# A change to a kernel

A Trainium2 kernel in raw Bass. Each change is traced through the code before it is run; then its result is given, and at the end why.

## The inputs

From the reference program:

~~~python
kernel_name = 'mk_sandwich_d1_jaxref_r4_3d54b5'
_drawn_inputs = setup_inputs
def setup_inputs(seed: int=0):
    np.random.seed(seed)
    _w = jnp.asarray
    def _L0_attn_setup():
        import jax, jax.numpy as jnp
        import numpy as np
        D_M = 256
        D_K = 256
        D_V = 256
        key = jax.random.key(seed)
        k1, k2, k3 = jax.random.split(key, 3)
        t = jax.random.normal(k1, (4, 512, D_M), dtype=jnp.float32)
        W_qkv = jax.random.normal(k2, (2 * D_K + D_V, D_M), dtype=jnp.float32) * (1.0 / np.sqrt(D_M))
        b_qkv = jax.random.normal(k3, (2 * D_K + D_V,), dtype=jnp.float32) * 0.01
        return {'t': t, 'W_qkv': W_qkv, 'b_qkv': b_qkv}
    _L0_attn_in = _L0_attn_setup()
    def _L0_ffn_setup():
        import jax, jax.numpy as jnp
        import numpy as np
        DIM = 256
        HIDDEN = 768
        SCALE = 1.0 / 127.0
        def _dequant(w_int, dtype):
            return w_int.astype(dtype) * jnp.asarray(SCALE, dtype)
        key = jax.random.key(seed)
        k_x, k_g, k_u, k_d = jax.random.split(key, 4)
        x = jax.random.normal(k_x, (4, 512, DIM), dtype=jnp.float32)
        w_gate = jax.random.randint(k_g, (HIDDEN, DIM), -127, 128, dtype=jnp.int32)
        w_up = jax.random.randint(k_u, (HIDDEN, DIM), -127, 128, dtype=jnp.int32)
        w_down = jax.random.randint(k_d, (DIM, HIDDEN), -127, 128, dtype=jnp.int32)
        return {'x': x, 'w_gate': w_gate, 'w_up': w_up, 'w_down': w_down}
    _L0_ffn_in = _L0_ffn_setup()
    _d = {'L0_attn_t': _L0_attn_in['t'], 'L0_attn_W_qkv': _L0_attn_in['W_qkv'], 'L0_attn_b_qkv': _L0_attn_in['b_qkv'], 'L0_ffn_w_gate': _L0_ffn_in['w_gate'], 'L0_ffn_w_up': _L0_ffn_in['w_up'], 'L0_ffn_w_down': _L0_ffn_in['w_down']}
    _x0 = _d['L0_attn_t']
    _d['L0_attn_t'] = jax.random.normal(jax.random.fold_in(jax.random.key(seed), 1), (16, 1024, 256), dtype=_x0.dtype)
    del _x0
    return _d
def setup_inputs(seed=0):
    import zlib
    import numpy as np
    out = dict(_drawn_inputs(seed))
    spreads = {}
    factors = {}
    for name, (base, spread) in spreads.items():
        noise = np.random.default_rng([zlib.crc32(name.encode()), seed]).standard_normal(out[name].shape)
        drawn = base * np.exp(spread * noise) if base else spread * noise
        out[name] = jnp.asarray(drawn.astype(out[name].dtype))
    for name, factor in factors.items():
        out[name] = (out[name] * factor).astype(out[name].dtype)
    return out
~~~

## The kernel

This version passes the check below. Parts that the changes do not touch are left out, as marked.

~~~python
# ... lines 1 to 11 stand in the diff
        self.count = {}
    def put(self, engine, fn, waits=(), sig=None, step=1):
        got = None
        if sig is not None:
            self.count[sig] = self.count.get(sig, 0) + step
            got = (sig, self.count[sig])
        self.ops[engine].append((fn, [w for w in waits if w is not None], sig, step))
        return got
    def play(self, engine, handle, sems, part, seen, *args):
        for fn, waits, sig, step in part:
            for name, value in waits:
                if seen.get(name, 0) < value:
                    handle.wait_ge(sems[name], value)
                    seen[name] = value
            inst = fn(handle, *args)
            if sig is not None:
# ... lines 28 to 34 stand in the diff
    AX = mybir.AxisListType
    ctx = ExitStack()
    with ctx:
        def sb(name, shape, dt=f32):
            return ctx.enter_context(nc.sbuf_tensor(name, shape, dt))
# ... lines 40 to 63 stand in the diff
        bvb = sb("bvb", [128, D])
        one1 = sb("one1", [1, 128])
        ones = sb("ones", [128, 1])
        mhalf = sb("mhalf", [128, NT])
# ... lines 68 to 73 stand in the diff
        st4, mv4, rs4 = sb("st4", [128, 4, 6]), sb("mv4", [128, 4, 2]), sb("rs4", [128, 4])
        nmx = sb("nmx", [128, 4])
        rsum = sb("rsum", [128, 8])
        rinv = sb("rinv", [128, 8])
        SB = [pb("S0", [128, 1024]), pb("S1", [128, 1024])]
        TB = [pb("T0", [128, 512]), pb("T1", [128, 512])]
        OB = [pb("O0", [128, 512]), pb("O1", [128, 512])]
        q = Queues()
        put = q.put
        sfree = [(), ()]
        tfree = [(), ()]
        ofree = [(), ()]
        tturn = [0]
        def tbank():
# ... lines 88 to 104 stand in the diff
            terms = []
            for sh, sl, mh, ml in pairs:
                terms += [(sh, mh), (sh, ml), (sl, mh)]
            for i, (s, m) in enumerate(terms):
                last = pe.matmul(out, s, m, start=(start and i == 0), stop=(stop and i == len(terms) - 1))
            return last
        wq_s = X[1][:, 0:6, :]
        stage = [gs[:, 0:4, :], gs[:, 4:6, :], ft[:, :, :], hf[:, 0, :].rearrange("p (c d) -> p c d", d=D)]
        d_t = [yt[:, 0:3, :].rearrange("p a b -> p (a b)"), yn[:, 0:3, :].rearrange("p a b -> p (a b)")]
        l_w = put("act", lambda e: e.dma_start(wq_s, wqkv_d.rearrange("(c p) d -> p c d", p=128)), (), "d_wqkv", 16)
        l_b = put("act", lambda e: e.dma_start(b1[:, :], b_d.rearrange("(a n) -> a n", a=1)), (), "d_bias", 16)
        loads = {}
        def load_x(b, after=()):
            loads[b] = put("sp", lambda e: e.dma_start(X[b % 2][:, :, :], x_d[b, :, :].rearrange("(p t) d -> p t d", t=NT)),
                           after, f"d_x{b % 2}", 16)
        halves = [put("sp", lambda e, h=h: e.dma_start(
            X[0][:, 4 * h:4 * h + 4, :], x_d[0, :, :].rearrange("(p t) d -> p t d", t=NT)[:, 4 * h:4 * h + 4, :]), (), f"d_x0{'ab'[h]}", 16)
            for h in range(2)]
        for w, (dram, name) in enumerate(((wg_d, "d_g"), (wu_d, "d_u"))):
            for n, (c0, c1) in enumerate(((0, 4), (4, 6))):
                l = put("sp", lambda e, w=w, n=n, c0=c0, c1=c1, dram=dram: e.dma_start(
                    stage[2 * w + n].bitcast(i32), dram[c0 * 128:c1 * 128, :].rearrange("(c p) d -> p c d", p=128)), (), name, 16)
            if w == 0:
                l_g = l
        l_u = l
        for i in range(2):
            l_d = put("sp", lambda e, i=i: e.dma_start(d_t[i].bitcast(i32), wd_d[i * 128:(i + 1) * 128, :]), (), "d_d", 16)
        c_id = put("pool", lambda e: e.memset(ident[:, :], 0.0), (), "p_const")
        c_id = put("pool", lambda e: e.affine_select(out=ident[:, :], in_=ident[:, :], compare_op=ALU.not_equal,
                                                     fill=1.0, base=0, pattern=[[-1, 128]], channel_multiplier=1),
                   [c_id], "p_const")
        c_on = put("pool", lambda e: e.memset(ones[:, :], 1.0), (), "p_const")
        c_on = put("pool", lambda e: e.memset(one1[:, :], 1.0), (), "p_const")
        c_on = put("pool", lambda e: e.memset(mhalf[:, :], -0.5), (), "p_const")
        last = {}
        def norm_stats(srcs, st, mv, ts, waits, after):
            got = [put("dve", lambda e, s=s, t=t: e.bn_stats(st[:, t, :], s), w, "v_st") for s, t, w in zip(srcs, ts, waits)]
# ... lines 142 to 149 stand in the diff
            X_ = X[b % 2]
            for t0, t1 in parts:
# ... lines 152 to 158 stand in the diff
            X_ = X[b % 2]
            for t in range(NT):
                last[f"xn{t}"] = put("dve", lambda e, t=t: e.tensor_scalar(
                    xn[:, t, :], X_[:, t, :], scalar1=mv1[:, t, 0:1], scalar2=rs1[:, t:t + 1],
                    op0=ALU.subtract, op1=ALU.mult), [last[f"rs1_{t}"], last.get(f"xl{t}"), last.get("xT_pe")], "v_xn")
# ... lines 164 to 179 stand in the diff
                                                  start=True, stop=True), [l_b, c_on], "t_w")
        v0 = put("dve", lambda e: e.tensor_copy(bq[:, :], pb_[:, 0:2]), [m], "v_w")
        for dj in range(2):
# ... lines 183 to 196 stand in the diff
            else:
                k, ps, free = None, *bank
            n = len(blocks)
            m = put("pe", lambda e, **_: [
                e.transpose(ps[:, j * 128:(j + 1) * 128], blk, ident[:, :]) for j, blk in enumerate(blocks)][-1],
                    [*ready, *free], "t_tr")
# ... lines 203 to 209 stand in the diff
        V_ok = []
# ... lines 211 to 224 stand in the diff
                [xn[:, t + j, d * 128:(d + 1) * 128] for d in range(2) for j in range(2)],
                xTh[:, :, t * 128:(t + 2) * 128], xTl[:, :, t * 128:(t + 2) * 128],
                [last[f"xn{t + 1}"], c_id], [last.get("S")], bank)
        def zproj(b, g):
            for dj in range(2):
                k = tbank()
                m = put("pe", lambda e, k=k, dj=dj, **_: mm3(e, TB[k][:, :], [
# ... lines 232 to 240 stand in the diff
            k, col = i % 2, i * 128
            m = None
            for half in range(2):
                m = put("pe", lambda e, half=half, **_: mm3(e, SB[k][:, half * 512:(half + 1) * 512], [
                    (zTh[:, dj, col:col + 128], zTl[:, dj, col:col + 128],
                     xTh[:, dj, half * 512:(half + 1) * 512], xTl[:, dj, half * 512:(half + 1) * 512]) for dj in range(2)]),
# ... lines 247 to 260 stand in the diff
            last[f"exp{c}"] = e_
            last[f"e{i}"] = e_
        def ptrans(b, g, t):
            i = 4 * g + t
            pbuf = i % 3
            for half in range(2):
                m, ok = transposed([P[:, pbuf, (4 * half + j) * 128:(4 * half + j + 1) * 128] for j in range(4)],
                                   PTh[:, 4 * half:4 * half + 4, t * 128:(t + 1) * 128],
                                   PTl[:, 4 * half:4 * half + 4, t * 128:(t + 1) * 128],
                                   [last[f"e{i}"]], [last.get("PV"), last.get("DN")])
                last[f"PTok{half}"] = ok
            last[f"PT{pbuf}"] = m
        def pv(b, g, between=None):
            last[f"rinv{g}"] = put("dve", lambda e: e.reciprocal(rinv[:, 4 * g:4 * g + 4], rsum[:, 4 * g:4 * g + 4]),
                                   [last[f"e{4 * g + 3}"], last.get(f"Y{g}")], "v_rinv")
            for dh in range(2):
                for q0 in range(0, NT, 4):
                    if between:
                        between(2 * dh + q0 // 4)
                    m = put("pe", lambda e, dh=dh, q0=q0, **_: mm3(e, OB[dh][:, :], [
                        (xh[:, kt, dh * 128:(dh + 1) * 128], xl[:, kt, dh * 128:(dh + 1) * 128],
                         PTh[:, kt, :], PTl[:, kt, :]) for kt in range(q0, q0 + 4)], q0 == 0, q0 == 4),
                            [*last[f"PTok{q0 // 4}"], last["xhat"], *ofree[dh]], "t_PV")
                last[f"PVm{dh}"] = m
# ... lines 285 to 291 stand in the diff
            todo = []
            for t0 in ts[::2]:
                pair = []
                for t in (t0, t0 + 1):
                    if t == 3 and between:
                        between()
                    out, free, setfree = banks(t)
                    m = put("pe", lambda e, t=t, out=out, **_: mm3(e, out, [
                        (oTh[:, dh, t * 128:(t + 1) * 128], oTl[:, dh, t * 128:(t + 1) * 128],
                         Vh[:, dh, :], Vl[:, dh, :]) for dh in range(2)]),
                            [*last["oT"], *V_ok, *free], "t_Y")
                    pair.append((t, out))
                last["Yp"] = m
                todo.append((m, pair, setfree))
            last["Ytodo"] = todo
        def after_y(b, g):
            X_ = X[b % 2]
            for m, pair, setfree in last["Ytodo"]:
                ys = []
                for t, out in pair:
                    i = 4 * g + t
                    ys.append(put("dve", lambda e, t=t, i=i, out=out: e.scalar_tensor_tensor(
                        out=yt[:, t, :], in0=out, scalar=rinv[:, i:i + 1], in1=bvb[:, :], op0=ALU.mult, op1=ALU.add),
                            [m, last[f"rinv{g}"], last.get(f"yadd{t}"), last.get("wprep"), bias_ok], "v_y"))
                last[f"Y{g}"] = ys[-1]
                setfree(ys[-1])
# ... lines 318 to 324 stand in the diff
                n = put("dve", lambda e, t=t: e.tensor_scalar(
                    yt[:, t, :], yt[:, t, :], scalar1=mv2[:, t, 0:1], scalar2=rs2[:, t:t + 1],
                    op0=ALU.subtract, op1=ALU.mult), [r], "v_yn")
                last[f"yadd{t}"] = put("pool", lambda e, t=t, i=i: e.tensor_tensor(
                    out=X_[:, i, :], in0=X_[:, i, :], in1=yt[:, t, :], op=ALU.add),
                    [n, last["xnorm_of"][b]], "p_x2")
                if t == 1:
                    yield
            yield
            for t0 in (0, 2):
                ts = (t0, t0 + 1)
# ... lines 336 to 342 stand in the diff
                last[f"yn{t}"] = put("dve", lambda e, t=t, i=i: e.tensor_scalar(
                    yn[:, t, :], X_[:, i, :], scalar1=mv3[:, t, 0:1], scalar2=rs3[:, t:t + 1],
                    op0=ALU.subtract, op1=ALU.mult), [r, last.get(f"ynT{t}")], "v_yn2")
                if t == 1:
                    yield
        def ytrans(b, g, banks=(None, None)):
            for t in (1, 3):
                m, ok = transposed(
                    [yn[:, t - 1, 0:128], yn[:, t, 0:128], yn[:, t - 1, 128:256], yn[:, t, 128:256]],
                    yTh[:, :, (t - 1) * 128:(t + 1) * 128], yTl[:, :, (t - 1) * 128:(t + 1) * 128],
                    [last[f"yn{t}"]], [last.get("GU")], banks[t // 2])
                last[f"ynT{t}"] = last[f"ynT{t - 1}"] = m
            last["yT"] = ok
        def passes(e, out, terms, start=True, stop=True):
            for i, (s_, m_) in enumerate(terms):
                last_ = e.matmul(out, s_, m_, start=(start and i == 0), stop=(stop and i == len(terms) - 1))
            return last_
        def gate_up(b, g, c):
            k, r = c % 2, c % 3
            for n, (wh, wl) in enumerate(((Gh, Gl), (Uh, Ul))):
                cs = slice(c * 128, (c + 1) * 128)
                m = put("pe", lambda e, three, n=n, wh=wh, wl=wl: passes(
                    e, SB[k][:, n * 512:(n + 1) * 512],
                    [(wh[:, di, cs], yTh[:, di, :]) for di in range(2)] +
                    [(wl[:, di, cs], yTh[:, di, :]) for di in range(2) if three], stop=False),
                        [last["yT"][0], *sfree[k]], "t_GU")
                m = put("pe", lambda e, three, n=n, wh=wh: passes(
# ... lines 370 to 379 stand in the diff
            for d in ([c - 1] if c else []) + ([c] if c == NC - 1 else []):
                hsplit(g, d)
        def hsplit(g, c):
            r, p = c % 3, last[f"p{c}"]
# ... lines 384 to 390 stand in the diff
        def down(b, g, between=None, at_once=False):
            X_ = X[b % 2]
            done, outs = [], {}
            for t in range(4):
                if t == 3 and between:
                    between()
                k = t // 2
                out = OB[k][:, (t % 2) * 256:(t % 2) * 256 + 256]
                for c0, c1 in (((0, NC - 3), (NC - 3, NC - 2), (NC - 2, NC - 1), (NC - 1, NC)) if t == 0 else ((0, NC),)):
                    ts_ = slice(t * 128, (t + 1) * 128)
                    m = put("pe", lambda e, three, out=out, c0=c0, c1=c1, ts_=ts_: passes(
                        e, out, [(h_[:, c, ts_], w_[:, c, :]) for c in range(c0, c1)
                                 for h_, w_ in ((PTh, Wh), (PTl, Wh), *(((PTh, Wl),) if three else ()))],
                        c0 == 0, c1 == NC),
                            [*last[f"hT{c1 - 1}"], *ofree[k]], "t_DN")
                last["DN"] = m
                outs[t] = out
                if t % 2 == 0:
# ... lines 409 to 415 stand in the diff
            last["down"] = (b, g, done)
        def down_end(b, g, done, ts=range(4)):
            X_ = X[b % 2]
            final = len(ts) == 2
            for t in ts:
                i, k = 4 * g + t, t // 2
                m, r, out = done[t]
                n = put("dve", lambda e, t=t, out=out: e.tensor_scalar(
                    ft[:, t, :], out, scalar1=mv4[:, t, 0:1], scalar2=rs4[:, t:t + 1],
                    op0=ALU.subtract, op1=ALU.mult), [m, r, last.get(f"fadd{t}")], "v_f")
                last[f"fn{t}"] = n
                a = put("dve" if final else "pool", lambda e, t=t, i=i: e.tensor_tensor(
                    out=X_[:, i, :], in0=X_[:, i, :], in1=ft[:, t, :], op=ALU.add), [n], "v_out" if final else "p_out")
                last[f"fadd{t}"] = a
                if t % 2 == 1:
                    ofree[k] = (n,)
            i0, i1 = 4 * g + ts[0], 4 * g + ts[-1] + 1
            o = put("sp", lambda e: e.dma_start(out_d[b, :, :].rearrange("(p t) d -> p t d", t=NT)[:, i0:i1, :],
                                               X_[:, i0:i1, :]), [a], f"d_out{b % 2}", 16)
            last[f"out{b % 2}"] = o
        def t_banks():
            pair = {}
            def banks(t):
                if t % 2 == 0:
                    pair["k"] = tbank()
                    free = tfree[pair["k"]]
                else:
                    free = ()
                k = pair["k"]
                def setfree(y):
                    tfree[k] = (y,)
                return TB[k][:, (t % 2) * 256:(t % 2) * 256 + 256], free, setfree
            return banks
        def s_half(k, j):
            return SB[k][:, j * 512:(j + 1) * 512], sfree[k]
        def s_used(k, readers):
            sfree[k] = (*sfree[k], *readers)
        def s_banks(k):
            first, ys = sfree[k], []
            def banks(t):
                def setfree(y):
                    ys.append(y)
                    sfree[k] = tuple(ys)
                return SB[k][:, t * 256:(t + 1) * 256], first, setfree
            return banks
        for t in range(0, NT, 2):
            xtrans(0, t)
        zproj(0, 0)
        zproj(0, 1)
        def ffn_weights():
            cv = []
            for n in range(4):
                cv.append(put("dve", lambda e, n=n: e.tensor_copy(stage[n], stage[n].bitcast(i32)), [(l_g, l_u)[n // 2]], "v_w"))
# ... lines 469 to 489 stand in the diff
            last["fl"] = r
        def ffn_flag():
            k = tbank()
            m = put("pe", lambda e, k=k, **_: e.matmul(TB[k][0:1, 0:1], fl[:, 4:5], ones[:, 0:1], start=True, stop=True),
                    [last["fl"], c_on, *tfree[k]], "t_w")
            last["flag"] = put("dve", lambda e, k=k: e.tensor_copy(flag[0:1, 0:1], TB[k][0:1, 0:1]), [m], "v_w")
            tfree[k] = (last["flag"],)
        prep = ffn_weights()
        def step(side, n=1):
            for _ in range(n):
                next(side, None)
        for b in range(B):
            more = b + 1 < B
            scores(b, 0, 0)
            if b:
                down(b - 1, 1)
            expo(b, 0, 0)
            xsplit(b, (0, 1))
            if b == 0:
                value_weights()
                load_x(1, V_ok)
            for t in (1, 2, 3):
                scores(b, 0, t)
                ptrans(b, 0, t - 1)
                expo(b, 0, t)
                if t == 1 and b:
                    down_end(*last["down"])
                    if more:
                        load_x(b + 1, [last[f"out{(b + 1) % 2}"]])
                xsplit(b, (2 * t, 2 * t + 1))
            scores(b, 1, 0)
            ptrans(b, 0, 3)
            expo(b, 1, 0)
            scores(b, 1, 1)
            expo(b, 1, 1)
            if b:
                pv(b, 0)
            else:
                pv(b, 0, between=lambda n: step(prep, (1, 3, 3, 3)[n]))
                step(prep, 99)
            if more:
                stats1(b + 1)
                xnorm(b + 1)
            pv_out(b, 0)
            if b == 0:
                ffn_flag()
                n_prologue = len(q.ops["pe"])
            ptrans(b, 1, 0)
            scores(b, 1, 2)
            ptrans(b, 1, 1)
            expo(b, 1, 2)
            scores(b, 1, 3)
            ptrans(b, 1, 2)
            expo(b, 1, 3)
            ymm(b, 0, range(4), s_banks(0), between=lambda: ptrans(b, 1, 3))
            side = after_y(b, 0)
            if more:
                xtrans(b + 1, 0, s_half(1, 0))
                xtrans(b + 1, 2, s_half(1, 1))
                s_used(1, last["xT0"])
            step(side, 4)
            def read_first(n):
                if n == 2:
                    pv_out(b, 1, (0,))
                    step(side, 4)
            pv(b, 1, between=read_first)
            pv_out(b, 1, (1,))
            step(side, 99)
            if more:
                zproj(b + 1, 0)
            ytrans(b, 0, (s_half(0, 0), s_half(0, 1)))
            s_used(0, last["yT"])
            if more:
                xtrans(b + 1, 4, s_half(1, 0))
                xtrans(b + 1, 6, s_half(1, 1))
                s_used(1, last["xT1"])
            ymm(b, 1, range(4), t_banks())
            side = after_y(b, 1)
            step(side)
            for c, n in enumerate((1, 1, 1, 1, 1, 0)):
# ... lines 570 to 576 left out
            for c in range(NC):
# ... lines 578 to 584 left out
        def _(e):
# ... lines 586 to 589 left out
        def _(e):
            q.play("pool", e, sems, q.ops["pool"], {})
        @block.scalar
        def _(e):
            q.play("act", e, sems, q.ops["act"], {})
        @block.vector
        def _(e):
            q.play("dve", e, sems, q.ops["dve"], {})
        @block.tensor
        def _(e):
            def run(part, seen, three):
                for fn, waits, sig, step in part:
                    for name, value in waits:
                        if seen.get(name, 0) < value:
                            e.wait_ge(sems[name], value)
                            seen[name] = value
                    inst = fn(e, three=three)
                    if sig is not None:
                        inst.then_inc(sems[sig], step)
# ... lines 609 to 617 left out
def kernel(**inputs):
    import numpy as _np
    import concourse.bacc as _bacc
    from concourse import mybir as _mybir
    from concourse.bass_utils import run_bass_kernel_spmd as _run
    nc = _bacc.Bacc("TRN2", target_bir_lowering=False, num_devices=1)
    arrays, args = {}, []
    for name in _INS:
        a = _np.ascontiguousarray(inputs[name])
        arrays[f"in_{name}"] = a
        args.append(nc.dram_tensor(f"in_{name}", a.shape, _mybir.dt.from_np(a.dtype), kind="ExternalInput").ap())
    out = nc.dram_tensor("out_x", (B, N, D), _mybir.dt.float32, kind="ExternalOutput").ap()
# ... lines 630 to 632 left out
~~~

## The check

Each version is built for the chip and then run in the instruction-level simulator with its race detector on. The run must end, and the outputs must be finite and agree with the reference within bounds. A version can fail by a data race, a semaphore race, a deadlock, NaN or inf, wrong values, a read of memory that it has not written, or a refusal by the build. The simulator fills memory that was never written with NaN and refuses most reads of bytes that still belong to an earlier tile.

## Change 1, to the kernel above

~~~diff
--- before.py
+++ after.py
@@ -1,11 +1,16 @@
 import concourse.bass as bass
 from concourse import mybir
 from contextlib import ExitStack
+import math
 B, N, D, F = 16, 1024, 256, 768
 NT = N // 128
 NC = F // 128
 EPS = 1e-5
 SCALE = 1.0 / 127.0
+XS = 2.0 ** 11
+LNP = 15.0 * math.log(2.0)
+OS = 2.0 ** -25
+ZS = 2.0 ** -20
 class Queues:
     def __init__(self):
         self.ops = {e: [] for e in ("pe", "act", "dve", "pool", "sp")}
@@ -28,7 +33,7 @@
                 inst.then_inc(sems[sig], step)
 def sandwich(nc, x_d, wqkv_d, b_d, wg_d, wu_d, wd_d, out_d):
     f32 = mybir.dt.float32
-    f32r = mybir.dt.float32r
+    f16 = mybir.dt.float16
     i32 = mybir.dt.int32
     ALU = mybir.AluOpType
     ACT = mybir.ActivationFunctionType
@@ -40,24 +45,24 @@
         def pb(name, shape):
             return ctx.enter_context(nc.psum_tensor(name, shape, f32))
         X = [sb(f"X{i}", [128, NT, D]) for i in range(2)]
-        xh, xl = sb("xh", [128, NT, D], f32r), sb("xl", [128, NT, D], f32r)
-        xTh, xTl = sb("xTh", [128, 2, N], f32r), sb("xTl", [128, 2, N], f32r)
-        zTh, zTl = sb("zTh", [128, 2, N], f32r), sb("zTl", [128, 2, N], f32r)
+        xh, xl = sb("xh", [128, NT, D], f16), sb("xl", [128, NT, D], f16)
+        xTh, xTl = sb("xTh", [128, 2, N], f16), sb("xTl", [128, 2, N], f16)
+        zTh, zTl = sb("zTh", [128, 2, N], f16), sb("zTl", [128, 2, N], f16)
         P = sb("P", [128, 3, N])
-        PTh, PTl = sb("PTh", [128, NT, 512], f32r), sb("PTl", [128, NT, 512], f32r)
-        oTh, oTl = sb("oTh", [128, 2, 512], f32r), sb("oTl", [128, 2, 512], f32r)
-        yTh, yTl = sb("yTh", [128, 2, 512], f32r), sb("yTl", [128, 2, 512], f32r)
+        PTh, PTl = sb("PTh", [128, NT, 512], f16), sb("PTl", [128, NT, 512], f16)
+        oTh, oTl = sb("oTh", [128, 2, 512], f16), sb("oTl", [128, 2, 512], f16)
+        yTh, yTl = sb("yTh", [128, 2, 512], f16), sb("yTl", [128, 2, 512], f16)
         xn = sb("xn", [128, NT, D])
         yt = sb("yt", [128, 4, D])
         yn = sb("yn", [128, 4, D])
         hf = sb("hf", [128, 3, 512])
         gs = sb("gs", [128, NC, D])
         ft = sb("ft", [128, 4, D])
-        Ah, Al = sb("Ah", [128, 2, D], f32r), sb("Al", [128, 2, D], f32r)
-        Vh, Vl = sb("Vh", [128, 2, D], f32r), sb("Vl", [128, 2, D], f32r)
-        Gh, Gl = sb("Gh", [128, 2, F], f32r), sb("Gl", [128, 2, F], f32r)
-        Uh, Ul = sb("Uh", [128, 2, F], f32r), sb("Ul", [128, 2, F], f32r)
-        Wh, Wl = sb("Wh", [128, NC, D], f32r), sb("Wl", [128, NC, D], f32r)
+        Ah, Al = sb("Ah", [128, 2, D], f16), sb("Al", [128, 2, D], f16)
+        Vh, Vl = sb("Vh", [128, 2, D], f16), sb("Vl", [128, 2, D], f16)
+        Gh, Gl = sb("Gh", [128, 2, F], f16), sb("Gl", [128, 2, F], f16)
+        Uh, Ul = sb("Uh", [128, 2, F], f16), sb("Ul", [128, 2, F], f16)
+        Wh, Wl = sb("Wh", [128, NC, D], f16), sb("Wl", [128, NC, D], f16)
         cb = sb("cb", [128, 2])
         bq = sb("bq", [128, 2])
         b1 = sb("b1", [1, 3 * D])
@@ -68,6 +73,13 @@
         ident = sb("ident", [128, 128])
         fl = sb("fl", [128, 8])
         flag = sb("flag", [1, 1], i32)
+        am = sb("am", [128, 9])
+        ax = sb("ax", [1, 6])
+        pw = sb("pw", [1, 16])
+        sc1 = sb("sc1", [128, 6])
+        sc2 = sb("sc2", [128, 6])
+        zw = sb("zw", [128, 2, 512])
+        mxs = sb("mxs", [128, 4])
         st1, mv1, rs1 = sb("st1", [128, NT, 6]), sb("mv1", [128, NT, 2]), sb("rs1", [128, NT])
         st2, mv2, rs2 = sb("st2", [128, 4, 6]), sb("mv2", [128, 4, 2]), sb("rs2", [128, 4])
         st3, mv3, rs3 = sb("st3", [128, 4, 6]), sb("mv3", [128, 4, 2]), sb("rs3", [128, 4])
@@ -88,17 +100,15 @@
             i = tturn[0] % 2
             tturn[0] += 1
             return i
-        def f(ap):
-            return ap.bitcast(f32)
-        def split(src, hi, lo, ready, after=(), bias=None):
-            if bias is None:
+        def split(src, hi, lo, ready, after=(), scale=None):
+            if scale is None:
                 h = put("act", lambda e: e.activation(hi, src, ACT.Copy), [ready, *after], "a_hi")
-                l = put("dve", lambda e: e.tensor_tensor(out=lo, in0=src, in1=f(hi), op=ALU.subtract),
+                l = put("dve", lambda e: e.tensor_tensor(out=lo, in0=src, in1=hi, op=ALU.subtract),
                         [ready, h, *after], "v_lo")
             else:
-                h = put("act", lambda e: e.activation(hi, src, ACT.Identity, bias=bias), [ready, *after], "a_hi")
-                l = put("dve", lambda e: e.scalar_tensor_tensor(out=lo, in0=src, scalar=bias, in1=f(hi),
-                                                               op0=ALU.add, op1=ALU.subtract),
+                h = put("act", lambda e: e.activation(hi, src, ACT.Copy, scale=scale), [ready, *after], "a_hi")
+                l = put("dve", lambda e: e.scalar_tensor_tensor(out=lo, in0=src, scalar=scale, in1=hi,
+                                                               op0=ALU.mult, op1=ALU.subtract),
                         [ready, h, *after], "v_lo")
             return h, l
         def mm3(pe, out, pairs, start=True, stop=True):
@@ -142,8 +152,9 @@
             for t, a, w in zip(ts, got, after):
                 m = put("dve", lambda e, t=t: e.bn_aggr(mv[:, t, :], st[:, t, :]), [a, w], "v_mv")
             return m
-        def inv_std(rs, mv, eps, waits, sig):
-            a = put("pool", lambda e: e.tensor_scalar(rs, mv, scalar1=eps, scalar2=None, op0=ALU.add), waits, sig)
+        def inv_std(rs, mv, eps, waits, sig, mul=None):
+            a = put("pool", lambda e: e.tensor_scalar(rs, mv, scalar1=eps, scalar2=mul, op0=ALU.add,
+                                                      **({} if mul is None else {"op1": ALU.mult})), waits, sig)
             return put("pool", lambda e: e.tensor_tensor(out=rs, in0=rs, in1=mhalf[:, 0:rs.shape[1]], op=ALU.pow),
                        [a, c_on], sig)
         def stats1(b, parts=((0, NT),)):
@@ -152,7 +163,7 @@
                 ready = halves[t0 // 4] if b == 0 else loads[b]
                 m = norm_stats([X_[:, t, :] for t in range(t0, t1)], st1, mv1, range(t0, t1), [[ready]] * NT,
                                [last.get(f"xn{t}") for t in range(t0, t1)])
-                r = inv_std(rs1[:, t0:t1], mv1[:, t0:t1, 1], EPS, [m], "p_rs1")
+                r = inv_std(rs1[:, t0:t1], mv1[:, t0:t1, 1], EPS, [m], "p_rs1", XS ** -2)
                 for t in range(t0, t1):
                     last[f"rs1_{t}"] = r
         def xnorm(b):
@@ -164,16 +175,11 @@
             last["xnorm_of"] = {**last.get("xnorm_of", {}), b: last[f"xn{NT - 1}"]}
         stats1(0, ((0, 4), (4, 8)))
         xnorm(0)
+        pa = SB[0].rearrange("p (a n) -> p a n", a=2)[:, :, 0:D]
         for di in range(2):
-            ps = SB[0][:, di * 512:di * 512 + D]
-            m = put("pe", lambda e, di=di, ps=ps, **_: [
-                e.matmul(ps, wq_s[:, c, di * 128:(di + 1) * 128], wq_s[:, 2 + c, :],
+            m_A = put("pe", lambda e, di=di, **_: [
+                e.matmul(pa[:, di, :], wq_s[:, c, di * 128:(di + 1) * 128], wq_s[:, 2 + c, :],
                          start=(c == 0), stop=(c == 1)) for c in range(2)][-1], [l_w], "t_w")
-            h = put("act", lambda e, di=di, ps=ps: e.activation(Ah[:, di, :], ps, ACT.Copy, scale=1.0 / 16), [m], "a_hi")
-            l = put("dve", lambda e, di=di, ps=ps: e.scalar_tensor_tensor(
-                out=Al[:, di, :], in0=ps, scalar=1.0 / 16, in1=f(Ah[:, di, :]),
-                op0=ALU.mult, op1=ALU.subtract), [m, h], "v_lo")
-        A_ok = sfree[0] = (h, l)
         pb_, pc_ = OB[0], OB[1]
         for c in range(2):
             m = put("pe", lambda e, c=c, **_: e.matmul(pb_[:, c:c + 1], b1[0:1, c * 128:(c + 1) * 128], one1[0:1, 0:1],
@@ -183,14 +189,48 @@
             m = put("pe", lambda e, dj=dj, **_: [
                 e.matmul(pc_[:, dj:dj + 1], wq_s[:, 2 + c, dj * 128:(dj + 1) * 128], bq[:, c:c + 1],
                          start=(c == 0), stop=(c == 1)) for c in range(2)][-1], [l_w, v0], "t_w")
-        m = put("pe", lambda e, **_: e.matmul(pc_[:, 256:512], one1[0:1, :], b1[0:1, 2 * D:3 * D], start=True, stop=True),
+        m_b = put("pe", lambda e, **_: e.matmul(pc_[:, 256:512], one1[0:1, :], b1[0:1, 2 * D:3 * D], start=True, stop=True),
                 [c_on], "t_w")
-        v1 = put("dve", lambda e: e.tensor_scalar(cb[:, :], pc_[:, 0:2], scalar1=1.0 / 16, scalar2=None, op0=ALU.mult),
-                 [m], "v_w")
-        v2 = put("dve", lambda e: e.tensor_copy(bvb[:, :], pc_[:, 256:512]), [m], "v_w")
-        ofree[0], ofree[1] = (v0,), (v2,)
-        bias_ok = v2
-        def transposed(blocks, out_h, out_l, ready, after=(), bank=None):
+        def abs_max(n, src, waits, factor=1.0):
+            m = put("dve", lambda e: e.tensor_reduce(am[:, n:n + 1], src, axis=AX.XY if len(src.shape) == 3 else AX.X,
+                                                     op=ALU.max, apply_absolute_value=True), waits, "v_w")
+            if factor != 1.0:
+                m = put("dve", lambda e: e.tensor_scalar(am[:, n:n + 1], am[:, n:n + 1], scalar1=factor, scalar2=None,
+                                                         op0=ALU.mult), [m], "v_w")
+            return m
+        def powers(c0, c1, bank, free, ready, floor):
+            n = c1 - c0
+            m = put("pe", lambda e, **_: [e.matmul(bank[0:1, (c - c0) * 128:(c - c0 + 1) * 128], am[:, c:c + 1], ident[:, :],
+                                                   start=True, stop=True) for c in range(c0, c1)][-1],
+                    [ready, c_id, *free], "t_w")
+            v = put("dve", lambda e: e.tensor_reduce(
+                ax[0:1, c0:c1], bank[0:1, 0:n * 128].rearrange("p (a n) -> p a n", n=128), axis=AX.X, op=ALU.max), [m], "v_w")
+            v = put("dve", lambda e: e.tensor_scalar(ax[0:1, c0:c1], ax[0:1, c0:c1], scalar1=floor, scalar2=None,
+                                                     op0=ALU.max), [v], "v_w")
+            up, down_ = pw[0:1, 2 * c0:2 * c0 + n], pw[0:1, 2 * c0 + n:2 * c0 + 2 * n]
+            v = put("dve", lambda e: e.tensor_scalar(up.bitcast(i32), ax[0:1, c0:c1].bitcast(i32),
+                                                     scalar1=0x7F800000, scalar2=None, op0=ALU.bitwise_and), [v], "v_w")
+            v = put("dve", lambda e: e.reciprocal(down_, up), [v], "v_w")
+            m = put("pe", lambda e, **_: e.matmul(bank[:, 384:384 + 2 * n], one1[0:1, :], pw[0:1, 2 * c0:2 * c0 + 2 * n],
+                                                  start=True, stop=True), [v, c_on], "t_w")
+            return m, [bank[:, 384 + i:385 + i] for i in range(2 * n)]
+        def scaled(dst, src, k, waits):
+            return put("dve", lambda e: e.tensor_scalar(dst, src, scalar1=k, scalar2=None, op0=ALU.mult), waits, "v_w")
+        abs_max(1, wq_s[:, 4:6, :], [l_w])
+        x0 = abs_max(0, pa, [m_A])
+        x1 = abs_max(5, pc_[:, 0:2], [m_b], 2.0 ** -10)
+        x1 = put("dve", lambda e: e.tensor_tensor(out=am[:, 0:1], in0=am[:, 0:1], in1=am[:, 5:6], op=ALU.max), [x0, x1], "v_w")
+        m, (pA, pV, iA, iV) = powers(0, 2, pb_, (v0,), x1, 2.0 ** -100)
+        sA, sC, sS, sV, eps2, iV_ = (sc1[:, n:n + 1] for n in range(6))
+        for dst, src, k in ((sA, iA, 2.0 ** 14), (sC, iA, 2.0 ** 5), (sS, pA, 2.0 ** -20), (sV, iV, 2.0 ** 14),
+                            (iV_, iV, 1.0), (eps2, iV, EPS ** 0.5)):
+            s1_ok = scaled(dst, src, k, [m])
+        s2_ok = put("dve", lambda e: e.tensor_tensor(out=eps2, in0=eps2, in1=eps2, op=ALU.mult), [s1_ok], "v_w")
+        A_ok = sfree[0] = split(pa, Ah[:, :, :], Al[:, :, :], s1_ok, scale=sA)
+        bias_ok = scaled(cb[:, :], pc_[:, 0:2], sC, [s1_ok])
+        v2 = scaled(bvb[:, :], pc_[:, 256:512], iV_, [s1_ok])
+        ofree[0], ofree[1] = (s1_ok,), (v2,)
+        def transposed(blocks, out_h, out_l, ready, after=(), bank=None, scale=None):
             if bank is None:
                 k = tbank()
                 ps, free = TB[k], tfree[k]
@@ -203,7 +243,7 @@
             src = ps[:, 0:n * 128]
             if len(out_h.shape) == 3:
                 src = src.rearrange("p (a b) -> p a b", a=out_h.shape[1])
-            h, l = split(src, out_h, out_l, m, after)
+            h, l = split(src, out_h, out_l, m, after, scale)
             if bank is None:
                 tfree[k] = (h, l)
             return m, (h, l)
@@ -211,14 +251,14 @@
         def value_weights():
             for di in range(2):
                 _, ok = transposed([wq_s[:, 4 + c, di * 128:(di + 1) * 128] for c in range(2)],
-                                   Vh[:, di, :], Vl[:, di, :], [l_w, c_id])
+                                   Vh[:, di, :], Vl[:, di, :], [l_w, c_id, s1_ok], scale=sV)
             V_ok.extend(ok)
         def xsplit(b, ts):
             for t in ts:
                 h = put("act", lambda e, t=t: e.activation(xh[:, t, :], xn[:, t, :], ACT.Copy),
                         [last[f"xn{t}"], last.get("PV")], "a_xh")
                 last[f"xl{t}"] = put("pool", lambda e, t=t: e.tensor_tensor(
-                    out=xl[:, t, :], in0=xn[:, t, :], in1=f(xh[:, t, :]), op=ALU.subtract), [h, last.get("PV")], "p_xl")
+                    out=xl[:, t, :], in0=xn[:, t, :], in1=xh[:, t, :], op=ALU.subtract), [h, last.get("PV")], "p_xl")
             last["xhat"] = last[f"xl{ts[-1]}"]
         def xtrans(b, t, bank=None):
             last["xT_pe"], last[f"xT{t // 4}"] = transposed(
@@ -232,9 +272,15 @@
                     (Ah[:, di, dj * 128:(dj + 1) * 128], Al[:, di, dj * 128:(dj + 1) * 128],
                      xTh[:, di, g * 512:(g + 1) * 512], xTl[:, di, g * 512:(g + 1) * 512]) for di in range(2)]),
                         [*A_ok, *last[f"xT{g}"], *tfree[k]], "t_z")
-                h, l = split(TB[k][:, :], zTh[:, dj, g * 512:(g + 1) * 512], zTl[:, dj, g * 512:(g + 1) * 512],
-                             m, [bias_ok, last.get("S")], bias=cb[:, dj:dj + 1])
-                tfree[k] = (h, l)
+                hi, lo = zTh[:, dj, g * 512:(g + 1) * 512], zTl[:, dj, g * 512:(g + 1) * 512]
+                h = put("act", lambda e, k=k, dj=dj, hi=hi: e.activation(hi, TB[k][:, :], ACT.Identity, bias=cb[:, dj:dj + 1],
+                                                                        scale=ZS), [m, bias_ok, last.get("S")], "a_hi")
+                w = put("dve", lambda e, k=k, dj=dj: e.tensor_scalar(zw[:, dj, :], TB[k][:, :], scalar1=ZS, scalar2=cb[:, dj:dj + 1],
+                                                                   op0=ALU.mult, op1=ALU.add), [m, h, bias_ok, last.get(f"zw{dj}")], "v_zw")
+                l = put("pool", lambda e, dj=dj, hi=hi, lo=lo: e.tensor_tensor(out=lo, in0=zw[:, dj, :], in1=hi, op=ALU.subtract),
+                        [w, h, last.get("S")], "p_zl")
+                last[f"zw{dj}"] = l
+                tfree[k] = (h, w)
             last[f"z{g}"] = (h, l)
         def scores(b, g, t):
             i = (4 * g + t)
@@ -247,14 +293,16 @@
                         [*last[f"z{g}"], *last[f"xT{half}"], *sfree[k]], "t_S")
             last["S"] = m
             c = i % 4
-            x = put("dve", lambda e: e.tensor_reduce(nmx[:, c:c + 1], SB[k][:, :], axis=AX.X, op=ALU.max, negate=True),
-                    [m, last.get(f"exp{c}")], "v_max")
+            x = put("dve", lambda e: e.tensor_reduce(mxs[:, c:c + 1], SB[k][:, :], axis=AX.X, op=ALU.max, negate=True),
+                    [m], "v_max")
+            x = put("dve", lambda e: e.tensor_scalar(nmx[:, c:c + 1], mxs[:, c:c + 1], scalar1=sS, scalar2=LNP,
+                                                     op0=ALU.mult, op1=ALU.add), [x, last.get(f"exp{c}")], "v_max")
             last[f"max{i}"] = x
             last[f"Sm{i}"] = m
         def expo(b, g, t):
             i = 4 * g + t
             k, c, pbuf = i % 2, i % 4, i % 3
-            e_ = put("act", lambda e: e.activation(P[:, pbuf, :], SB[k][:, :], ACT.Exp, bias=nmx[:, c:c + 1],
+            e_ = put("act", lambda e: e.activation(P[:, pbuf, :], SB[k][:, :], ACT.Exp, bias=nmx[:, c:c + 1], scale=sS,
                                                   accum_out=rsum[:, i:i + 1]),
                      [last[f"max{i}"], last.get(f"PT{pbuf}"), last.get("wprep"), last.get(f"rinv{g}")], "a_exp")
             sfree[k] = (e_,)
@@ -285,7 +333,7 @@
             last["PV"] = m
         def pv_out(b, g, dhs=(0, 1)):
             for dh in dhs:
-                h, l = split(OB[dh][:, :], oTh[:, dh, :], oTl[:, dh, :], last[f"PVm{dh}"], [last.get("Yp")])
+                h, l = split(OB[dh][:, :], oTh[:, dh, :], oTl[:, dh, :], last[f"PVm{dh}"], [last.get("Yp")], OS)
                 ofree[dh] = (h, l)
                 last["oT"] = (h, l)
         def ymm(b, g, ts, banks, between=None):
@@ -318,7 +366,7 @@
                 ts = [t for t, _ in pair]
                 mv = norm_stats([yt[:, t, :] for t in ts], st2, mv2, ts, [[y] for y in ys], [last.get(f"yadd{t}") for t in ts])
                 yield
-            r = inv_std(rs2[:, :], mv2[:, :, 1], EPS, [mv], "p_rs2")
+            r = inv_std(rs2[:, :], mv2[:, :, 1], eps2, [mv, s2_ok], "p_rs2")
             yield
             for t in range(4):
                 i = 4 * g + t
@@ -336,7 +384,7 @@
                 mv = norm_stats([X_[:, 4 * g + t, :] for t in ts], st3, mv3, ts, [[last[f"yadd{t}"]] for t in ts],
                                 [last.get(f"yn{t}") for t in ts])
                 yield
-            r = inv_std(rs3[:, :], mv3[:, :, 1], EPS, [mv], "p_rs3")
+            r = inv_std(rs3[:, :], mv3[:, :, 1], EPS, [mv], "p_rs3", XS ** -2)
             yield
             for t in range(4):
                 i = 4 * g + t
@@ -370,10 +418,10 @@
                     e, SB[k][:, n * 512:(n + 1) * 512], [(wh[:, di, cs], yTl[:, di, :]) for di in range(2)], start=False),
                         [last["yT"][1]], "t_GU")
                 if n == 0:
-                    s = put("act", lambda e: e.activation(hf[:, r, :], SB[k][:, 0:512], ACT.Silu, scale=SCALE),
-                            [m, last.get("wprep"), last.get(f"hl{r}"), last.get(f"hh{r}")], "a_silu")
+                    s = put("act", lambda e: e.activation(hf[:, r, :], SB[k][:, 0:512], ACT.Silu, scale=sc2[:, 3:4]),
+                            [m, last["sc2"], last.get("wprep"), last.get(f"hl{r}"), last.get(f"hh{r}")], "a_silu")
             last["GU"] = m
-            p = put("dve", lambda e: e.scalar_tensor_tensor(out=hf[:, r, :], in0=SB[k][:, 512:1024], scalar=SCALE,
+            p = put("dve", lambda e: e.scalar_tensor_tensor(out=hf[:, r, :], in0=SB[k][:, 512:1024], scalar=sc2[:, 4:5],
                                                             in1=hf[:, r, :], op0=ALU.mult, op1=ALU.mult), [m, s], "v_h")
             sfree[k] = (s, p)
             last[f"p{c}"] = p
@@ -384,7 +432,7 @@
             hh = put("act", lambda e: e.activation(PTh[:, c, :], hf[:, r, :], ACT.Copy),
                      [p, last["PV"], last.get("DN")], "a_hh")
             eng = "dve" if c >= NC - 2 - (g == 0) else "pool"
-            hl = put(eng, lambda e: e.tensor_tensor(out=PTl[:, c, :], in0=hf[:, r, :], in1=f(PTh[:, c, :]), op=ALU.subtract),
+            hl = put(eng, lambda e: e.tensor_tensor(out=PTl[:, c, :], in0=hf[:, r, :], in1=PTh[:, c, :], op=ALU.subtract),
                      [p, hh, last["PV"], last.get("DN")], "v_hl" if eng == "dve" else "p_hl")
             last[f"hh{r}"], last[f"hl{r}"] = hh, hl
             last[f"hT{c}"] = (hh, hl)
@@ -409,7 +457,7 @@
                     continue
                 ts = (t - 1, t)
                 mv = norm_stats([outs[u] for u in ts], st4, mv4, ts, [[m]] * 2, [last.get(f"fn{u}") for u in ts])
-                r = inv_std(rs4[:, t - 1:t + 1], mv4[:, t - 1:t + 1, 1], EPS * 127.0 * 127.0, [mv, last.get(f"fn{t}")], "p_rs4")
+                r = inv_std(rs4[:, t - 1:t + 1], mv4[:, t - 1:t + 1, 1], sc2[:, 5:6], [mv, last["sc2"], last.get(f"fn{t}")], "p_rs4")
                 done += [(m, r, outs[u]) for u in ts]
                 if at_once:
                     down_end(b, g, done, ts)
@@ -469,21 +517,44 @@
             for i in range(2):
                 cd = put("dve", lambda e, i=i: e.tensor_copy(d_t[i], d_t[i].bitcast(i32)), [l_d], "v_w")
             yield
+            for n in range(2):
+                abs_max(2 + n, stage[2 * n], [cv[2 * n]])
+                v = abs_max(6 + n, stage[2 * n + 1], [cv[2 * n + 1]])
+                v = put("dve", lambda e, n=n: e.tensor_tensor(out=am[:, 2 + n:3 + n], in0=am[:, 2 + n:3 + n], in1=am[:, 6 + n:7 + n],
+                                                              op=ALU.max), [v], "v_w")
+            abs_max(4, d_t[0], [cd])
+            v = abs_max(8, d_t[1], [cd])
+            v = put("dve", lambda e: e.tensor_tensor(out=am[:, 4:5], in0=am[:, 4:5], in1=am[:, 8:9], op=ALU.max), [v], "v_w")
+            k = tbank()
+            m, (pG, _, _, iG, iU, iD) = powers(2, 5, TB[k], tfree[k], v, 1.0)
+            sW = [sc2[:, n:n + 1] for n in range(3)]
+            for dst, src, f_ in ((sW[0], iG, 2.0 ** 6), (sW[1], iU, 2.0 ** 6), (sW[2], iD, 2.0 ** 6),
+                                 (sc2[:, 3:4], pG, SCALE * 2.0 ** -17), (sc2[:, 4:5], iG, 2.0 ** -13),
+                                 (sc2[:, 5:6], iG, 2.0 ** 10 * EPS ** 0.5 / (SCALE * SCALE))):
+                w_s = scaled(dst, src, f_, [m])
+            tfree[k] = (w_s,)
+            v = w_s
+            for n, f_ in enumerate((2.0 ** -6, 2.0 ** -6)):
+                v = put("dve", lambda e, n=n, f_=f_: e.scalar_tensor_tensor(
+                    out=sc2[:, 5:6], in0=sc2[:, 5:6], scalar=f_, in1=sW[n + 1], op0=ALU.mult, op1=ALU.mult), [v], "v_w")
+            last["sc2"] = put("dve", lambda e: e.tensor_tensor(out=sc2[:, 5:6], in0=sc2[:, 5:6], in1=sc2[:, 5:6], op=ALU.mult),
+                              [v], "v_w")
+            yield
             for w, (h_, l_) in enumerate(((Gh, Gl), (Uh, Ul))):
                 for c0, c1 in ((0, 4), (4, 6)):
                     src = stage[2 * w + c0 // 4]
                     for di in range(2):
                         m, w_ok = transposed([src[:, c - c0, di * 128:(di + 1) * 128] for c in range(c0, c1)],
                                              h_[:, di, c0 * 128:c1 * 128], l_[:, di, c0 * 128:c1 * 128],
-                                             [cv[2 * w + c0 // 4], c_id])
+                                             [cv[2 * w + c0 // 4], w_s, c_id], scale=sW[w])
                         yield
             for c0 in range(0, NC, 2):
                 m, w_ok = transposed([d_t[j % 2][:, (c0 + j // 2) * 128:(c0 + j // 2 + 1) * 128] for j in range(4)],
-                                     Wh[:, c0:c0 + 2, :], Wl[:, c0:c0 + 2, :], [cd, c_id])
+                                     Wh[:, c0:c0 + 2, :], Wl[:, c0:c0 + 2, :], [cd, w_s, c_id], scale=sW[2])
                 yield
             last["wprep"] = m
             for n, w in enumerate((Gl, Ul, Wl)):
-                r = put("dve", lambda e, n=n, w=w: e.tensor_reduce(fl[:, n:n + 1], f(w[:, :, :]), axis=AX.XY, op=ALU.max,
+                r = put("dve", lambda e, n=n, w=w: e.tensor_reduce(fl[:, n:n + 1], w[:, :, :], axis=AX.XY, op=ALU.max,
                                                                    apply_absolute_value=True), [*w_ok], "v_w")
             r = put("dve", lambda e: e.tensor_reduce(fl[:, 3:4], fl[:, 0:3], axis=AX.X, op=ALU.max), [r], "v_w")
             r = put("dve", lambda e: e.tensor_scalar(fl[:, 4:5], fl[:, 3:4], scalar1=0.0, scalar2=None, op0=ALU.not_equal), [r], "v_w")
~~~

### Trace

1. The hunks in order:
- Constants: `XS`=2^11, `LNP`=15 ln 2, `OS`=2^-25, `ZS`=2^-20.
- Split operands in SBUF go from f32r to f16.
- New SBUF: `am`, `ax`, `pw`, `sc1`, `sc2`, `zw`, `mxs`.
- `split` takes `scale`; `inv_std` takes `mul`.
- The A product goes through the view `pa` of `SB[0]`.
- `abs_max`, `powers`, `scaled` are new and use `OB[0]`, `OB[1]` and later a `TB` bank.
- `bias_ok` now names the write of `cb`.
- `zproj` gets `v_zw` and `p_zl`; `scores` and `expo` get `sS` and `mxs`.
- `eps2`, `sc2[:, 3:6]` and the flag path change.

2. Space. The f16 tensors halve. `xh` and `xl` alone drop from 16 KiB to 8 KiB per partition; `zw` adds 4 KiB and the rest is tens of bytes. The total shrinks.

3. Do fp16 ranges hold for x? `(var+eps)*XS**-2` to the power -0.5 is 2^11/std. At 6 sigma this is about 12300, below 65504.

4. A. `up` is the exponent field of the maximum, so pA <= max < 2pA. `sA`=2^14/pA gives |A| < 2^15. PSUM z is then 2^25 z/pA, and `ZS` makes it 2^5 z/pA. `cb` is `c*iA*2^5`, the same unit. A's entries have std near 1/16, so pA is about 0.25; z has std near 1, stored near 128, with wide room. The `x1` term with factor 2^-10 bounds c/pA below 2^11, so `cb` stays below 2^16 in f32.

5. Scores. 2^5/pA times 2^11 is 2^16/pA. `sS`=pA*2^-20 leaves 2^-4, the old 1/16. `mxs` is the negated max, and `nmx = mxs*sS + LNP`, so exp peaks at 2^15=32768, legal in fp16. `rsum` carries the same 2^15.

6. Output of attention. 2^11*2^15*2^-25 = 2. Could the unnormalised sum overflow? Logits have std near 1, row sums of exp(s-max) are tens, so oT is tens to hundreds. V carries 2^14/pV; the product is 2^15 iV, and `rinv` removes 2^15. `bvb` is b*iV, and `eps2` is (iV sqrt(EPS))^2. The normalisation is consistent.

7. FFN. `powers(2,5)` gives `pG, _, _, iG, iU, iD`, which matches up[3], down[3] at `pw[4:10]`. Integer weights reach 127, so p=64 and `sW`=1: hi is exact and lo is zero. Gate PSUM is 2^17 iG g, and `sc2[3]`=pG*SCALE*2^-17 undoes it. The up factor `iG*2^-13` makes h = 16 iU iG silu u; is iG a slip for iU? The down product is 2^10 iU iG iD times silu·u·w. `sc2[5]` starts at iG*2^10*sqrt(EPS)/SCALE², then is multiplied by iU and iD, then squared. It matches. h is at most around 1200, which fits.

8. `powers` in hardware terms. n=2: matmuls `am[:, c:c+1]` by `ident` write bank[0, 0:256], after `v0` has read pb_[:,0:2] and after `c_id`. The broadcast writes 384:388 after the DVE reduce completed (`[v, c_on]`). n=3 writes 0:384, then 384:390, inside the 512 columns. `ax` 2:5 and `pw` 4:10 fit 6 and 16. Each start=True group is one matmul, so cleared bits harm nothing. The DVE chain waits `[v]` at every link, which the Trainium skill requires for same-engine read-after-write.

9. The mask: `scalar1=0x7F800000` with `bitwise_and` on int32 views. The Trainium skill's raw-bit mode section says an immediate there is a raw 32-bit pattern and AND is exact. Whether the builder encodes the Python int as those bits is not printed; the residual risk stays here. An operand of int32 in and out is the natural form.

10. `am` ordering. `abs_max(1)`, x0, x1 and the max all increment `v_w` from DVE, so the last value covers the earlier ones. In `ffn_weights` the combine for column 2 waits the count of `abs_max(6)`, which covers `abs_max(2)`; columns 3 and 4 likewise.

11. `pa`. `m_A` is the di=1 matmul of a count that covers di=0. x0 reads two banks of `SB[0]` after it. ACT reads `pa` after `s1_ok`, DVE waits `h`, so no collision. `sfree[0]` holds both readers.

12. `bias_ok` is now one tick before `v2`. Does `after_y` read `bvb` early? `ofree[1] = (v2,)` gates the first `t_PV` in `OB[1]`; `t_PV` gates `oT`, which gates `t_Y`, whose m `after_y` waits for. Closed. `cb` readers wait `bias_ok` directly.

13. `OB[0]`: PSUM readers of 384:388 end with eps2's `scaled`, which is `s1_ok`, and `ofree[0]=(s1_ok,)`. `cb` and `bvb` read `OB[1]` from DVE only, and `v2` is the last.

14. `zproj`. w waits `[m, h, ...]`, so the ACT and DVE reads of the TB bank do not overlap. `zw[dj]` is rewritten only after `zw{dj}`, the Pool read. Pool reads SBUF only. `tfree=(h, w)` covers both PSUM reads. `z1` carries the `p_zl` count covering dj=0 too. zTl's overwrite waits `last["S"]`.

15. `mxs[c]` write waits only m of S_i. The former read at i-4 precedes `exp{i-4}`; S_i's `sfree[k]` leads through exp i-2, which waited `v_max` of i-2, later than that read. Closed. `nmx` keeps its `exp{c}` wait.

16. `wq_s` lies in `X[1]`: does `load_x(1, V_ok)` overrun `abs_max(1)`? `value_weights` waits `s1_ok`, downstream of that reduce. The weight stages are read by `abs_max` before `w_s`, and every weight transpose waits `w_s`, so `wprep` covers them.

17. The extra `yield` moves work among steps; `step(prep, 99)` drains it before `ffn_flag`. `tbank` inside the generator sets `tfree[k]=(w_s,)` after the last PSUM read. New PE lambdas take `**_`.

18. Legality. Matmul pairs are both f16 or both f32. Transposes stay f32 into f32 PSUM. f16 is written only to SBUF. `ACT.Copy` gets an AP only as scale; the AP bias in `zproj` uses `Identity`. Pool's `eps2` and `sc2[:, 5:6]` are [128,1] f32 in SBUF, waited through `s2_ok` and `sc2`. `tensor_reduce` writes f32. `SB[0].rearrange` is on the tensor itself, a form the programming model shows.

19. Precision: hi plus lo keeps about 22 bits, and the scales put typical values well above fp16 subnormals, so the loss is near 2^-22.

20. Forecast: no fault found. The riskiest new access is `after_y`'s read of `bvb`, closed by `ofree[0], ofree[1] = (s1_ok,), (v2,)`. What remains is the encoding of the mask immediate and builder strictness on AP scales.

Verdict before the run: it passes the check (chance of passing: 80 in 100).

### Result

The version passed the check. It also gave the right result on a Trainium2 chip.

## Why change 1 passed

A near version failed with a data race:

~~~text
PsumBankConflict: PSUM bank conflict (core 0): DVE READ(T0) and the earlier Activation READ(T0) both use PSUM bank 4, partitions 0-31, and nothing orders them: the earlier instruction is Activation instruction #8 and engine DVE is only synchronized with Activation instructions through #7.
Prior Instruction I-2134 : ACT Activation wait:S[v_w]>=18 out=[dt.float16@zTh_set:[[2048, 128], [1, 512]]] in=[dt.float32@T0_set:[[512, 128], [1, 512]], dt.float32@cb_set:[[2, 128], [1, 1]], 0.00000095367431640625, 0] func=ActivationFunctionType.Identity  update:S[a_hi]++1
[cut]
~~~

From that version to this one (the hunks that bear on the fault; 3 others are left out):

~~~diff
--- before.py
+++ after.py
@@ -277,5 +277,5 @@
                                                                         scale=ZS), [m, bias_ok, last.get("S")], "a_hi")
                 w = put("dve", lambda e, k=k, dj=dj: e.tensor_scalar(zw[:, dj, :], TB[k][:, :], scalar1=ZS, scalar2=cb[:, dj:dj + 1],
-                                                                   op0=ALU.mult, op1=ALU.add), [m, bias_ok, last.get(f"zw{dj}")], "v_zw")
+                                                                   op0=ALU.mult, op1=ALU.add), [m, h, bias_ok, last.get(f"zw{dj}")], "v_zw")
                 l = put("pool", lambda e, dj=dj, hi=hi, lo=lo: e.tensor_tensor(out=lo, in0=zw[:, dj, :], in1=hi, op=ALU.subtract),
                         [w, h, last.get("S")], "p_zl")
~~~

In `zproj` one T bank has two readers on different engines: the ACT `Identity` activation into `zTh`, and the DVE `tensor_scalar` into `zw`. Both wait for the matmul `m` and for `bias_ok`, and without `h` in the DVE list neither waits for the other, so they could overlap. The DVE wait list `[m, h, bias_ok, last.get(f"zw{dj}")]` holds the second read until `h`, the activation, has completed. `tfree[k] = (h, w)` then keeps the next PE write off the bank until both reads are done.

The near version lacked `h` in that list. Its message names exactly this pair on T0, bank 4: the activation writing `zTh` and a DVE read, with DVE synchronized with ACT only through #7 while the reader is #8. The rule comes from the message, and the Trainium skill's PSUM page agrees: two engines on one bank and quadrant collide, reads against reads included. The removed bias form of `split` was protected by `[ready, h, *after]` on its DVE read.

The 3 other hunks between the two versions are not printed. The message does not reach them, so what they would have caused is not shown. The near version on a chip is also not run.

The value side holds because the powers of two cancel, for example 2^16/pA times pA·2^-20 is the old 1/16.

The trace in hindsight. The forecast was right. Step 14 decided it: w waits `[m, h, ...]`, so the two PSUM reads do not overlap. Steps 5 to 7 recount correctly: 2^11·2^15·2^-25 = 2, and 2^17·2^-13 = 16.

Step 2 is false in "the rest is tens of bytes": 36+24+64+24+24+16 = 188 bytes per partition, which changes nothing.

Step 20 ranks the `bvb` read as riskiest, while the near run broke at the T-bank read that step 14 had closed. Step 10 covers the `am` waits but does not mention that the separate columns 6, 7 and 8 avoid reusing column 5.

Step 9 left the mask immediate to a guess about the builder; the simulator and chip passes settle it, and the AP scales, for these inputs.

To carry over. When a split of a PSUM tile is rewritten so that ACT and DVE both read the bank directly, check that the second reader waits on the first, since two reads of one bank and quadrant also collide.
